# A change to a kernel

A Trainium2 kernel in raw Bass. Each change is traced through the code before it is run; then its result is given, and at the end why.

## The inputs

From the reference program:

~~~python
kernel_name = 'mk_adj_preln_d2_adj_r2_b6a19b'
~~~

The reference program's inputs, by name, type and shape:

~~~text
x: float32 [64, 128, 384]
adj: float32 [64, 128, 128]
L0_gnn_Wq: float32 [384, 384]
L0_gnn_Wk: float32 [384, 384]
L0_gnn_Wv: float32 [384, 384]
L0_gnn_bv: float32 [384]
L0_gnn_Wo: float32 [384, 384]
L0_gnn_bo: float32 [384]
L1_gnn_W_left: float32 [2, 384, 384]
L1_gnn_W_right: float32 [2, 384, 384]
L1_gnn_W_lin: float32 [2, 384, 384]
L1_gnn_b_lin: float32 [2, 384]
L1_gnn_ln_a: float32 [2, 384]
L1_gnn_ln_b: float32 [2, 384]
~~~

## The kernel

This version passes the check below. Parts that the changes do not touch are left out, as marked.

~~~python
from contextlib import ExitStack
import concourse.bass as bass
from concourse import mybir
ALU = mybir.AluOpType
ACT = mybir.ActivationFunctionType
F32 = mybir.dt.float32
F32R = mybir.dt.float32r
F16 = mybir.dt.float16
I32 = mybir.dt.int32
P = 128
H = 384
C = H // P
G = 2
T = G * P
NH = 12
D = H // NH
HC = P // D
DA = D + 1
HL = H + 2
L = 2
HI, LO = 0, 1
LN_EPS = 1e-5
GNN_EPS = 1e-3
SUM_EPS = 1e-10
# ... lines 25 to 31 stand in the diff
def w_right(l):
    return 5 + 3 * l
# ... lines 34 to 61 stand in the diff
    assert x_d.shape[1] == P and x_d.shape[2] == H and NG % 2 == 0
    with ExitStack() as ctx:
        def sb(name, shape, dt=F32):
# ... lines 65 to 76 stand in the diff
        lower = sb("lower", [P, P])
        bias_rows = sb("bias_rows", [P, H], F32R)
        pick = sb("pick", [P, 3, P], F32R)
        bo_all = sb("bo_all", [P, H])
        lna_all = sb("lna_all", [P, H])
        lnb_all = sb("lnb_all", [P, H])
        lna_col = sb("lna_col", [P, C])
        lnb_col = sb("lnb_col", [P, C])
        x_sb = sb("x_sb", [P, 2, G, H])
        adj_sb = sb("adj_sb", [P, 2, G, P])
# ... lines 87 to 89 left out
        q3 = sb("q3", [3 * D, NH, T], F16)
        k3 = sb("k3", [3 * D, NH, T], F16)
        v2 = sb("v2", [P, 2, G, NH, DA], F16)
        prob = sb("prob", [P, G, NH, P])
        pT = sb("pT", [P, 2, NH, P], F16)
        o_sb = sb("o_sb", [P, G, H])
        oT = sb("oT", [P, 2, C, P], F32R)
        x1 = sb("x1", [P, 2, G, H])
        rmax = sb("rmax", [P, G, NH])
        nmax = sb("nmax", [P, G, NH])
        row0 = sb("row0", [P, G, NH])
        rinv = sb("rinv", [P, G, NH])
# ... lines 102 to 104 left out
        hl = sb("hl", [P, 2, G, HL], F32R)
# ... lines 106 to 109 left out
        dT = sb("dT", [P, 2, G, P], F32R)
        c_sb = sb("c_sb", [P, G, H])
        mask = sb("mask", [P, G, 2, P])
        adjT = sb("adjT", [P, G, P])
        stats = {k: sb(f"stats_{k}", [P, G, 6]) for k in ("ln1", "ln2", "gnn")}
        mv = {k: sb(f"mv_{k}", [P, G, 2]) for k in ("ln1", "ln2", "gnn")}
        newton = {k: sb(f"newton_{k}", [P, 3, G]) for k in ("ln1", "ln2", "gnn")}
        inv = {k: sb(f"inv_{k}", [P, G]) for k in ("ln1", "ln2", "gnn")}
# ... lines 118 to 137 stand in the diff
        s_out = [sem("out0"), sem("out1")]
        hx_pick = work[:, 0:3 * P].rearrange("p (b q) -> p b q", b=3)
        ones_zeros = work[:, 3 * P:3 * P + 4 * G].rearrange("p (s g k) -> p s g k", s=2, g=G)
        def ge(eng, s, value):
# ... lines 142 to 175 stand in the diff
                    k = offset + ahead
                    if isinstance(first, int):
                        if 0 <= first + k < NG:
# ... lines 179 to 203 stand in the diff
                sp.dma_start(prob[:, m % 2, 0:C * C, :].rearrange("p (c a) b -> p c (a b)", c=C),
                             w_d[m].rearrange("(c p) o -> p c o", p=P)).then_inc(s_wload[m % 2], 16)
            def stack(dst, s, first, parts):
                for a in range(HC):
                    for r, part in enumerate(parts):
# ... lines 209 to 216 stand in the diff
                elif step == "a_qk2":
                    wait_drained(sp, "QK2", g)
                    stack(k3, s_k3, C, (HI, HI, LO))
                elif step == "b_ln1":
                    ge(sp, s_y, g + 1)
                    sp.dma_start(out_d[bass.ds(g * G, G), :, :].rearrange("g p h -> p g h"), x1[:, p, :, :]).then_inc(s_out[p], 16)
            walk(sp, run)
            for p in range(2):
                sp.wait_ge(s_out[p], 16 * (NG // 2))
        STACKED = 16 * 3 * HC
        @block.tensor
        def _(pe):
            def split_mm(out, pairs, first=True, last=True):
                n = 0
                for lhsT, rhs in pairs:
                    mm = pe.matmul(out, lhsT, rhs, start=(first and n == 0), stop=(last and n == len(pairs) - 1))
                    n += 1
                return mm
            def transposes(job, g, src, chunks):
                wait_bank(pe, job, g)
                for n, c in enumerate(chunks):
# ... lines 238 to 251 stand in the diff
                split_mm(bank(job)[:, 0:H], pairs).then_inc(full(job), 1)
            def run(step, g, p, n):
                if step == "a_t1":
                    ge(pe, s_xn1, g + 1)
                    transposes("T1a", g, xn1, (0, 1))
                    transposes("T1b", g, xn1, (2,))
                elif step[:4] == "a_qk":
                    k = int(step[4])
# ... lines 260 to 286 stand in the diff
                    ge(pe, s_exp, G * C * g + j * C + c + 1)
                    wait_bank(pe, job, g)
                    for a in range(HC):
                        mm = pe.transpose(bank(job)[:, a * P:(a + 1) * P], prob[:, j, c * HC + a, :], ident[:, :])
                    mm.then_inc(full(job), 1)
                elif step[:4] == "a_pv":
                    j = int(step[4])
                    job = f"PV{j}"
                    if j == 0:
                        wait_drained(pe, "V0", g)
                        wait_drained(pe, "V1", g)
# ... lines 298 to 300 left out
                    for h in range(NH):
                        for n, (a, b) in enumerate(PARTS):
                            mm = pe.matmul(bank(job)[:, h * DA:(h + 1) * DA], pT[:, a, h, :], v2[:, b, j, h, :],
                                           start=(h == 0 and n == 0), stop=(n == 2), skip_group_check=True)
                    mm.then_inc(full(job), 1)
                elif step[:4] == "a_ot":
                    j = int(step[4])
                    job = f"OT{j}"
                    wait_drained(pe, f"PV{j}", g)
                    wait_bank(pe, job, g)
                    for c in range(C):
                        mm = pe.transpose(bank(job)[:, c * P:(c + 1) * P], o_sb[:, j, c * P:(c + 1) * P], ident[:, :])
                    mm.then_inc(full(job), 1)
# ... lines 314 to 321 left out
                elif step == "b_at":
                    ge(pe, s_adjin[p], 16 * (n + 1))
                    wait_bank(pe, "AT", g)
                    for j in range(G):
                        mm = pe.transpose(bank("AT")[:, j * P:(j + 1) * P], adj_sb[:, p, j, :], ident[:, :])
                    mm.then_inc(full("AT"), 1)
                elif step[:3] == "b_n":
                    l, k = int(step[3]), int(step[4])
                    if k == 0 and l == 0:
                        wait_drained(pe, "T2a", g)
                        wait_drained(pe, "T2b", g)
                    if k == 0 and l == 1:
                        ge(pe, s_h1lo, g + 1)
                    outs = [(m(l), c) for m in (w_left, w_right) for c in range(C)][2 * k:2 * k + 2]
# ... lines 336 to 339 left out
                elif step[:3] == "b_u":
# ... lines 341 to 344 left out
                    wait_bank(pe, job, g)
                    for j in range(G):
                        tok = slice(j * P, (j + 1) * P)
                        mm = split_mm(bank(job)[:, j * 2 * P:(j + 1) * 2 * P],
# ... lines 349 to 361 stand in the diff
                    transposes("HTb", g, c_sb, (2,))
            pe.wait_ge(s_gconst, 1)
            walk(pe, run)
        @block.scalar
        def _(act):
            for m in range(NW):
                act.wait_ge(s_wload[m % 2], 16 * (m // 2 + 1))
# ... lines 369 to 382 stand in the diff
                    for j in range(G):
                        z = act.activation(xn1[:, j, :], x_sb[:, p, j, :], ACT.Relu, bias=shift["ln1"][:, j:j + 1], scale=inv["ln1"][:, j:j + 1])
                    z.then_inc(s_xn1, 1)
                elif step == "a_t1":
                    hi("T1a", g, hA[:, HI, 0:2, :], 2 * T, "p (c t) -> p c t", c=2)
                    hi("T1b", g, hA[:, HI, 2, :], T)
                elif step[:4] == "a_qk":
                    k = int(step[4])
                    hi(f"QK{k}", g, qk[:, HI, 2 * k:2 * k + 2, :], 2 * T, "p (c t) -> p c t", c=2)
                elif step[:3] == "a_v":
# ... lines 393 to 403 stand in the diff
                elif step[:4] == "a_ot":
# ... lines 405 to 410 stand in the diff
                    z.then_inc(s_xn2, 1)
                elif step == "a_t2":
                    hi("T2a", g, h0[:, HI, 0:2, :], 2 * T, "p (c t) -> p c t", c=2)
                    hi("T2b", g, h0[:, HI, 2, :], T)
                elif step == "b_at":
                    hi("AT", g, adjT[:, :, :], T, "p (g i) -> p g i", g=G)
# ... lines 417 to 420 left out
                elif step[:4] == "b_hl":
                    l, j = int(step[4]), int(step[5])
                    hi(f"HL{l}{j}", g, hl[:, HI, j, 0:H], H)
                elif step[:3] == "b_u":
                    l = int(step[3])
                    ge(act, s_w, L * g + l + 1)
                    act.activation(wu, wu, ACT.Exp, scale=1 / TEMPER).then_inc(s_e, 1)
# ... lines 428 to 441 stand in the diff
                    z.then_inc(s_z, 1)
                elif step == "b_ht":
                    for job, chunks in (("HTa", (0, 1)), ("HTb", (2,))):
                        wait_filled(act, job, g)
                        for n, c in enumerate(chunks):
                            r = act.activation(hx[:, c, :], bank(job)[:, n * T:(n + 1) * T], ACT.Relu, bias=lnb_col[:, c:c + 1], scale=lna_col[:, c:c + 1])
                        r.then_inc(free(job), 1)
            walk(act, run)
        @block.vector
        def _(dve):
            for m in range(NW):
                dve.wait_ge(s_whi, m + 1)
                dve.scalar_tensor_tensor(out=W[:, m, LO, :, :], in0=prob[:, m % 2, 0:C * C, :].rearrange("p (c a) b -> p c (a b)", c=C),
                                         scalar={WQ: Q_SCALE, WK: K_SCALE}.get(m, 1.0), in1=W[:, m, HI, :, :].bitcast(F32),
# ... lines 456 to 515 stand in the diff
                elif step[:4] == "a_qk":
                    k = int(step[4])
                    lo(f"QK{k}", g, qk[:, LO, 2 * k:2 * k + 2, :], qk[:, HI, 2 * k:2 * k + 2, :], 2 * T, "p (c t) -> p c t", c=2)
                elif step[:3] == "a_v":
# ... lines 520 to 539 stand in the diff
                    lo(f"P{j}{c}", g, pT[:, LO, hs, :], pT[:, HI, hs, :], HC * P, "p (h q) -> p h q", h=HC)
                elif step[:4] == "a_pv":
# ... lines 542 to 554 stand in the diff
                elif step[:4] == "a_ot":
                    j = int(step[4])
                    lo(f"OT{j}", g, oT[:, LO, :, :], oT[:, HI, :, :], H, "p (c q) -> p c q", c=C)
                elif step[:4] == "a_wo":
                    j = int(step[4])
                    job = f"WO{j}"
                    if j == 0:
                        ge(dve, s_xbo, g + 1)
                        ge(dve, s_out[p], 16 * n)
                    wait_filled(dve, job, g)
                    dve.tensor_tensor(x1[:, p, j, :], bank(job)[:, 0:H], x_sb[:, p, j, :], ALU.add).then_inc(free(job), 1)
# ... lines 566 to 572 stand in the diff
                elif step == "b_at":
                    wait_hi(dve, "AT", g)
                    dve.tensor_tensor(mask[:, :, 0, :], bank("AT")[:, 0:T].rearrange("p (g i) -> p g i", g=G),
                                      upper[:, :].unsqueeze(1).to_broadcast([P, G, P]), ALU.mult).then_inc(free("AT"), 1)
# ... lines 577 to 580 left out
                elif step[:4] == "b_hl":
                    l, j = int(step[4]), int(step[5])
                    lo(f"HL{l}{j}", g, hl[:, LO, j, 0:H], hl[:, HI, j, 0:H], H)
                elif step[:3] == "b_u":
                    l = int(step[3])
                    job = f"U{l}"
                    if l == 0:
                        wait_drained(dve, "AT", g)
                        ge(dve, s_mr, g + 1)
# ... lines 590 to 605 stand in the diff
                        dve.scalar_tensor_tensor(out=x1[:, p, :, :], in0=flat, scalar=0.0, in1=x1[:, p, :, :],
                                                 op0=ALU.max, op1=ALU.add).then_inc(s_y, 1)
                elif step == "b_ht":
# ... lines 609 to 625 stand in the diff
            pool.memset(upper[:, :], 1.0).then_inc(s_setup, 1)
            pool.memset(lower[:, :], 1.0).then_inc(s_setup, 1)
            pool.wait_ge(s_setup, 3)
# ... lines 629 to 634 left out
            pool.memset(v2[:, HI, :, :, D:DA], 1.0).then_inc(s_setup, 1)
            pool.memset(v2[:, LO, :, :, D:DA], 0.0).then_inc(s_setup, 1)
            pool.memset(ones_zeros, 0.0).then_inc(s_setup, 1)
# ... lines 638 to 643 stand in the diff
            for dst, src in ((bo_all[:, :], bo_d), (lna_all[:, :], lna_d[1]), (lnb_all[:, :], lnb_d[1])):
                pool.dma_start(dst, src.unsqueeze(0).to_broadcast([P, H])).then_inc(s_cload, 16)
            for dst, src in ((lna_col, lna_d[0]), (lnb_col, lnb_d[0])):
                for c in range(C):
                    pool.dma_start(dst[:, c:c + 1], src[c * P:(c + 1) * P].rearrange("(p a) -> p a", a=1)).then_inc(s_cload, 16)
# ... lines 649 to 656 left out
            def run(step, g, p, n):
                if step == "a_t1":
                    ge(pool, s_xn1, g + 1)
                    pool.tensor_tensor(x_sb[:, p, :, :], x_sb[:, p, :, :], bo_all[:, :].unsqueeze(1).to_broadcast([P, G, H]), ALU.add).then_inc(s_xbo, 1)
                elif step == "b_at":
                    wait_drained(pool, "AT", g)
                    if not (isinstance(g, int) and g == 0):
                        wait_drained(pool, "U1", g - 1)
                    pool.tensor_tensor(mask[:, :, 1, :], adj_sb[:, p, :, :], lower[:, :].unsqueeze(1).to_broadcast([P, G, P]), ALU.mult).then_inc(s_mr, 1)
                elif step[:3] == "b_u":
                    l = int(step[3])
                    wait_drained(pool, f"U{l}", g)
                    pool.tensor_tensor(wu, tu[:, :, 0, :], tu[:, :, 1, :], ALU.add).then_inc(s_w, 1)
                    ge(pool, s_e, L * g + l + 1)
                    pool.tensor_tensor(wu, wu, adjT[:, :, :], ALU.mult).then_inc(s_d, 1)
                    ge(pool, s_dhi, L * g + l + 1)
                    pool.tensor_tensor(dT[:, LO, :, :], wu, dT[:, HI, :, :].bitcast(F32), ALU.subtract).then_inc(s_dlo, 1)
                elif step == "b_ht":
                    ge(pool, s_h1hi, g + 1)
                    pool.tensor_tensor(h1[:, LO, :, :], hx, h1[:, HI, :, :].bitcast(F32), ALU.subtract).then_inc(s_h1lo, 1)
                elif step == "b_ln1":
                    ge(pool, s_z, L * g + 2)
                    pool.tensor_tensor(c_sb[:, :, :], c_sb[:, :, :], lna_all[:, :].unsqueeze(1).to_broadcast([P, G, H]), ALU.mult).then_inc(s_za, 1)
                    ge(pool, s_za, g + 1)
                    pool.tensor_tensor(c_sb[:, :, :], c_sb[:, :, :], lnb_all[:, :].unsqueeze(1).to_broadcast([P, G, H]), ALU.add).then_inc(s_zb, 1)
# ... lines 682 to 703 left out
~~~

## The check

Each version is built for the chip and then run in the instruction-level simulator with its race detector on. The run must end, and the outputs must be finite and agree with the reference within bounds. A version can fail by a data race, a semaphore race, a deadlock, NaN or inf, wrong values, a read of memory that it has not written, or a refusal by the build. The simulator fills memory that was never written with NaN and refuses most reads of bytes that still belong to an earlier tile.

## Change 1, to the kernel above

~~~diff
--- before.py
+++ after.py
@@ -25,7 +25,7 @@
 Q_SCALE = H ** -0.5 / 2 * 8
 K_SCALE = 1 / 8
 TEMPER = H ** 0.5
-RSQRT_MAGIC = 1597463007.0
+TINY = 1e-30
 WQ, WK, WV, WO = range(4)
 def w_left(l):
     return 4 + 3 * l
@@ -34,28 +34,26 @@
 def w_lin(l):
     return 6 + 3 * l
 NW = 4 + 3 * L
-A_JOBS = ["T1a", "T1b", "QK0", "QK1", "QK2", "V0", "V1", "S00", "S01", "S02", "S10", "S11", "S12",
-          "P00", "P01", "P02", "PV0", "OT0", "WO0", "P10", "P11", "P12", "PV1", "OT1", "WO1",
-          "T2a", "T2b"]
-B_JOBS = ["AT", "N00", "N01", "N02", "HL00", "HL01", "U0", "C00", "C01", "HTa", "HTb",
-          "N10", "N11", "N12", "HL10", "HL11", "U1", "C10", "C11"]
-A_BANKS = 5
-B_BANKS = 3
-A_HI = [j for j in A_JOBS if j[0] != "S" and j[:2] not in ("PV", "WO")]
-B_HI = [j for j in B_JOBS if j[0] in "NA" or j[:2] == "HL"]
+RINGS = {
+    "a_head": (3, ["T1a", "T1b", "QK0", "QK1", "QK2", "V0", "V1", "S00", "S01", "S02", "S10", "S11", "S12"]),
+    "a_tail": (3, ["P00", "P01", "P02", "PV0", "OT0", "WO0", "P10", "P11", "P12", "PV1", "OT1", "WO1", "T2a", "T2b"]),
+    "b": (2, ["AT", "N00", "N01", "N02", "U0", "HL00", "HL01", "C00", "C01", "HTa", "HTb",
+              "N10", "N11", "N12", "U1", "HL10", "HL11", "C10", "C11"]),
+}
+HI_JOBS = {
+    "a_head": ["T1a", "T1b", "QK0", "QK1", "QK2", "V0", "V1"],
+    "a_tail": ["P00", "P01", "P02", "OT0", "P10", "P11", "P12", "OT1", "T2a", "T2b"],
+    "b": ["AT", "N00", "N01", "N02", "HL00", "HL01", "N10", "N11", "N12", "HL10", "HL11"],
+}
 ORDER = [
-    ("a_ln1", 1), ("b_at", 0), ("b_n00", 0), ("b_n01", 0), ("a_t1", 1), ("b_n02", 0),
-    ("a_qk0", 1), ("b_hl00", 0), ("a_qk1", 1), ("b_hl01", 0), ("a_qk2", 1), ("b_u0", 0),
-    ("a_v0", 1), ("a_v1", 1), ("b_c00", 0), ("b_c01", 0), ("b_ln0", 0),
-    ("a_s00", 1), ("a_s01", 1), ("a_s02", 1), ("b_ht", 0), ("a_s10", 1), ("a_s11", 1), ("a_s12", 1),
-    ("a_p00", 1), ("a_p01", 1), ("a_p02", 1), ("a_pv0", 1), ("b_n10", 0), ("a_ot0", 1),
-    ("b_n11", 0), ("a_wo0", 1), ("a_p10", 1), ("a_p11", 1), ("a_p12", 1), ("b_n12", 0),
-    ("a_pv1", 1), ("b_hl10", 0), ("a_ot1", 1), ("b_hl11", 0), ("a_wo1", 1), ("b_u1", 0),
-    ("a_ln2", 1), ("b_c10", 0), ("b_c11", 0), ("b_ln1", 0), ("a_t2", 1),
+    ("b_at", 0), ("ld_adj", 2), ("b_n00", 0), ("a_p00", 1), ("a_p01", 1), ("a_p02", 1), ("b_n01", 0), ("a_pv0", 1),
+    ("b_n02", 0), ("a_ot0", 1), ("b_u0", 0), ("a_p10", 1), ("a_p11", 1), ("a_p12", 1), ("a_wo0", 1),
+    ("b_hl00", 0), ("a_pv1", 1), ("b_hl01", 0), ("a_ln1", 2), ("b_c0", 0), ("b_ln0", 0),
+    ("a_ot1", 1), ("a_t1", 2), ("a_wo1", 1), ("ld_x", 3), ("a_qk0", 2), ("a_ln2", 1), ("a_qk1", 2), ("a_qk2", 2), ("b_ht", 0),
+    ("a_v0", 2), ("a_t2", 1), ("a_v1", 2), ("b_n10", 0), ("b_n11", 0), ("b_n12", 0), ("b_u1", 0),
+    ("a_s0", 2), ("b_hl10", 0), ("a_s1", 2), ("b_hl11", 0), ("b_c1", 0), ("b_ln1", 0),
 ]
 CONST_LOADS = 2 + 3 + 2 * C
-LINKS_A = 2 * (2 + 2 + 9 + 1) + 4 * G
-LINKS_B = L * (2 + 2 + 9 + 3) + L * G
 AHEAD = max(ahead for _, ahead in ORDER)
 def build(nc, x_d, adj_d, w_d, bias_d, bo_d, lna_d, lnb_d, out_d):
     NG = x_d.shape[0] // G
@@ -65,12 +63,10 @@
             return ctx.enter_context(nc.sbuf_tensor(name, shape, dt))
         def sem(name):
             return ctx.enter_context(nc.semaphore(name))
-        banks_a = [ctx.enter_context(nc.psum_tensor(f"bank_a{i}", [P, 512], F32)) for i in range(A_BANKS)]
-        banks_b = [ctx.enter_context(nc.psum_tensor(f"bank_b{i}", [P, 512], F32)) for i in range(B_BANKS)]
-        full_a = [sem(f"full_a{i}") for i in range(A_BANKS)]
-        free_a = [sem(f"free_a{i}") for i in range(A_BANKS)]
-        full_b = [sem(f"full_b{i}") for i in range(B_BANKS)]
-        free_b = [sem(f"free_b{i}") for i in range(B_BANKS)]
+        banks = {r: [ctx.enter_context(nc.psum_tensor(f"bank_{r}{i}", [P, 512], F32)) for i in range(n)] for r, (n, _) in RINGS.items()}
+        full_sems = {r: [sem(f"full_{r}{i}") for i in range(n)] for r, (n, _) in RINGS.items()}
+        free_sems = {r: [sem(f"free_{r}{i}") for i in range(n)] for r, (n, _) in RINGS.items()}
+        hi_sems = {r: sem(f"hi_{r}") for r in RINGS}
         W = sb("weights", [P, NW, 2, C, H], F32R)
         ident = sb("ident", [P, P])
         upper = sb("upper", [P, P])
@@ -118,20 +114,24 @@
         shift = {k: sb(f"shift_{k}", [P, G]) for k in ("ln1", "ln2", "gnn")}
         sums = sb("sums", [P, G])
         rsum = sb("rsum", [P, G])
-        carrier = sb("carrier", [P, 1])
+        eps_cols = sb("eps_cols", [P, 2])
+        eps_col = {LN_EPS: eps_cols[:, 0:1], TINY: eps_cols[:, 1:2]}
+        carrier = sb("carrier", [P, 3 + G * C])
         s_wload = [sem("wload0"), sem("wload1")]
         s_setup = sem("setup")
+        s_setup_dve = sem("setup_vector")
         s_carrier = sem("carrier")
+        s_eps = sem("eps")
         s_whi, s_wlo, s_const, s_cload, s_gconst = (sem(n) for n in ("w_hi", "w_lo", "consts", "const_load", "gp_consts"))
         s_xin = [sem("x_in0"), sem("x_in1")]
         s_adjin = [sem("adj_in0"), sem("adj_in1")]
-        s_chain_a = sem("vector_chain_a")
         s_ln1, s_xn1, s_ln2, s_xn2, s_xbo = (sem(n) for n in ("ln1_stats", "xn1", "ln2_stats", "xn2", "x_plus_bo"))
-        s_hi_a = sem("hi_a")
         s_q3, s_k3 = sem("q3_in"), sem("k3_in")
         s_max, s_exp = sem("row_max"), sem("exps")
-        s_chain_b = sem("vector_chain_b")
-        s_hi_b = sem("hi_b")
+        chain = {k: sem(f"chain_{k}") for k in ("ln1", "ln2", "gnn", "pv", "sum")}
+        s_var = {k: sem(f"var_{k}") for k in ("ln1", "ln2", "gnn")}
+        s_ln = {k: sem(f"log_{k}") for k in ("ln1", "ln2", "gnn")}
+        s_guess = {k: sem(f"guess_{k}") for k in ("ln1", "ln2", "gnn")}
         s_mr, s_w, s_e, s_d, s_dhi, s_dlo = (sem(n) for n in ("mask_right", "u_sum", "exp_u", "delta", "delta_hi", "delta_lo"))
         s_rsum, s_lnb, s_z, s_h1hi, s_h1lo = (sem(n) for n in ("row_sum_inv", "gnn_stats", "normed", "h1_hi", "h1_lo"))
         s_za, s_zb, s_y = sem("scaled"), sem("shifted"), sem("result")
@@ -142,34 +142,34 @@
             if isinstance(value, int) and value <= 0:
                 return
             eng.wait_ge(s, value)
-        def ring(job, stage):
-            jobs, n = (A_JOBS, A_BANKS) if stage == "a" else (B_JOBS, B_BANKS)
-            at = jobs.index(job)
-            uses = len(range(at % n, len(jobs), n))
-            return at % n, at // n, uses
-        def stage_of(job):
-            return "a" if job in A_JOBS else "b"
+        def ring(job):
+            for r, (n, jobs) in RINGS.items():
+                if job in jobs:
+                    at = jobs.index(job)
+                    return r, at % n, at // n, len(range(at % n, len(jobs), n))
         def bank(job):
-            s = stage_of(job)
-            return (banks_a if s == "a" else banks_b)[ring(job, s)[0]]
+            r, at, _, _ = ring(job)
+            return banks[r][at]
         def full(job):
-            s = stage_of(job)
-            return (full_a if s == "a" else full_b)[ring(job, s)[0]]
+            r, at, _, _ = ring(job)
+            return full_sems[r][at]
         def free(job):
-            s = stage_of(job)
-            return (free_a if s == "a" else free_b)[ring(job, s)[0]]
+            r, at, _, _ = ring(job)
+            return free_sems[r][at]
         def wait_filled(eng, job, g):
-            _, at, uses = ring(job, stage_of(job))
-            ge(eng, full(job), uses * g + at + 1)
+            _, _, before, uses = ring(job)
+            ge(eng, full(job), uses * g + before + 1)
         def wait_drained(eng, job, g):
-            _, at, uses = ring(job, stage_of(job))
-            ge(eng, free(job), uses * g + at + 1)
+            _, _, before, uses = ring(job)
+            ge(eng, free(job), uses * g + before + 1)
         def wait_bank(eng, job, g):
-            _, at, uses = ring(job, stage_of(job))
-            ge(eng, free(job), uses * g + at)
+            _, _, before, uses = ring(job)
+            ge(eng, free(job), uses * g + before)
+        def hi_sem(job):
+            return hi_sems[ring(job)[0]]
         def wait_hi(eng, job, g):
-            jobs, s = (A_HI, s_hi_a) if stage_of(job) == "a" else (B_HI, s_hi_b)
-            ge(eng, s, len(jobs) * g + jobs.index(job) + 1)
+            jobs = HI_JOBS[ring(job)[0]]
+            ge(eng, hi_sem(job), len(jobs) * g + jobs.index(job) + 1)
         def walk(eng, run):
             def half(first, offset):
                 for step, ahead in ORDER:
@@ -179,25 +179,19 @@
                             run(step, first + k, (first + k) % 2, (first + k) // 2)
                     else:
                         run(step, first * 2 + k, k % 2, first + k // 2)
-            for h in range(-AHEAD, 2):
+            first = 1
+            last = (NG - AHEAD) // 2
+            for h in range(-AHEAD, 2 * first):
                 half(h, 0)
-            with eng.Fori(1, NG // 2 - 1) as pair:
+            with eng.Fori(first, last) as pair:
                 half(pair, 0)
                 half(pair, 1)
-            for h in range(NG - 2, NG):
+            for h in range(2 * last, NG):
                 half(h, 0)
         PARTS = [(HI, HI), (HI, LO), (LO, HI)]
         block = ctx.enter_context(nc.Block())
         @block.sync
         def _(sp):
-            def load(g, p):
-                if isinstance(g, int) and g >= NG:
-                    return
-                wait_drained(sp, "WO1", g - 2)
-                sp.dma_start(x_sb[:, p, :, :], x_d[bass.ds(g * G, G), :, :].rearrange("g p h -> p g h")).then_inc(s_xin[p], 16)
-                ge(sp, s_mr, g - 1)
-                sp.dma_start(adj_sb[:, p, :, :], adj_d[bass.ds(g * G, G), :, :].rearrange("g p h -> p g h")).then_inc(s_adjin[p], 16)
-            load(0, 0)
             for m in range(NW):
                 if m >= 2:
                     sp.wait_ge(s_wlo, m - 1)
@@ -209,8 +203,12 @@
                         sp.dma_start(dst[D * r:D * r + D, a:NH:HC, :],
                                      qk[D * a:D * a + D, part, first:first + C, :]).then_inc(s, 16)
             def run(step, g, p, n):
-                if step == "a_ln1":
-                    load(g + 1, 1 - p)
+                if step == "ld_x":
+                    wait_drained(sp, "WO1", g - 2)
+                    sp.dma_start(x_sb[:, p, :, :], x_d[bass.ds(g * G, G), :, :].rearrange("g p h -> p g h")).then_inc(s_xin[p], 16)
+                elif step == "ld_adj":
+                    ge(sp, s_mr, g - 1)
+                    sp.dma_start(adj_sb[:, p, :, :], adj_d[bass.ds(g * G, G), :, :].rearrange("g p h -> p g h")).then_inc(s_adjin[p], 16)
                 elif step == "a_qk1":
                     wait_drained(sp, "QK1", g)
                     stack(q3, s_q3, 0, (HI, LO, HI))
@@ -238,14 +236,19 @@
                     for j in range(G):
                         mm = pe.transpose(bank(job)[:, n * T + j * P:n * T + (j + 1) * P], src[:, j, c * P:(c + 1) * P], ident[:, :])
                 mm.then_inc(full(job), 1)
+            def need(m, g):
+                if isinstance(g, int) and g == 0:
+                    pe.wait_ge(s_wlo, m + 1)
             def project(job, g, outs, h):
                 wait_bank(pe, job, g)
+                need(max(m for m, _ in outs), g)
                 for n, (m, o) in enumerate(outs):
                     mm = split_mm(bank(job)[:, n * T:(n + 1) * T],
                                   [(W[:, m, a, c, o * P:(o + 1) * P], h[:, b, c, :]) for c in range(C) for a, b in PARTS])
                 mm.then_inc(full(job), 1)
             def rows(job, g, m, h, j, bias=None):
                 wait_bank(pe, job, g)
+                need(m, g)
                 pairs = [(h[:, a, c, j * P:(j + 1) * P], W[:, m, b, c, :]) for c in range(C) for a, b in PARTS]
                 if bias is not None:
                     pairs.append((pick[:, bias, :], bias_rows[:, :]))
@@ -260,27 +263,25 @@
                     if k == 0:
                         wait_drained(pe, "T1a", g)
                         wait_drained(pe, "T1b", g)
-                    if k == 0 and isinstance(g, int) and g == 0:
-                        pe.wait_ge(s_wlo, WK + 1)
                     outs = [(WQ, 0), (WQ, 1), (WQ, 2), (WK, 0), (WK, 1), (WK, 2)][2 * k:2 * k + 2]
                     project(f"QK{k}", g, outs, hA)
                 elif step[:3] == "a_v":
                     j = int(step[3])
                     if isinstance(g, int) and g == 0:
-                        pe.wait_ge(s_wlo, NW)
                         pe.wait_ge(s_const, 1)
                     rows(f"V{j}", g, WV, hA, j, bias=0)
                 elif step[:3] == "a_s":
-                    j, c = int(step[3]), int(step[4])
-                    job = f"S{j}{c}"
-                    if j == 0 and c == 0:
+                    j = int(step[3])
+                    if j == 0:
                         ge(pe, s_q3, STACKED * (g + 1))
                         ge(pe, s_k3, STACKED * (g + 1))
-                    wait_bank(pe, job, g)
-                    for a in range(HC):
-                        h = c * HC + a
-                        mm = pe.matmul(bank(job)[:, a * P:(a + 1) * P], q3[:, h, j * P:(j + 1) * P], k3[:, h, j * P:(j + 1) * P], start=True, stop=True)
-                    mm.then_inc(full(job), 1)
+                    for c in range(C):
+                        job = f"S{j}{c}"
+                        wait_bank(pe, job, g)
+                        for a in range(HC):
+                            h = c * HC + a
+                            mm = pe.matmul(bank(job)[:, a * P:(a + 1) * P], q3[:, h, j * P:(j + 1) * P], k3[:, h, j * P:(j + 1) * P], start=True, stop=True)
+                        mm.then_inc(full(job), 1)
                 elif step[:3] == "a_p" and step[3] != "v":
                     j, c = int(step[3]), int(step[4])
                     job = f"P{j}{c}"
@@ -349,13 +350,13 @@
                                       [(h[:, a, c, tok], n2[:, b, :, c, tok]) for c in range(C) for a, b in PARTS])
                     mm.then_inc(full(job), 1)
                 elif step[:3] == "b_c":
-                    l, j = int(step[3]), int(step[4])
-                    job = f"C{l}{j}"
-                    if j == 0:
-                        ge(pe, s_dlo, L * g + l + 1)
-                    wait_drained(pe, f"HL{l}{j}", g)
-                    wait_bank(pe, job, g)
-                    split_mm(bank(job)[:, 0:HL], [(dT[:, a, j, :], hl[:, b, j, :]) for a, b in PARTS]).then_inc(full(job), 1)
+                    l = int(step[3])
+                    ge(pe, s_dlo, L * g + l + 1)
+                    for j in range(G):
+                        job = f"C{l}{j}"
+                        wait_drained(pe, f"HL{l}{j}", g)
+                        wait_bank(pe, job, g)
+                        split_mm(bank(job)[:, 0:HL], [(dT[:, a, j, :], hl[:, b, j, :]) for a, b in PARTS]).then_inc(full(job), 1)
                 elif step == "b_ht":
                     ge(pe, s_z, L * g + 1)
                     transposes("HTa", g, c_sb, (0, 1))
@@ -369,14 +370,21 @@
                 act.activation(W[:, m, HI, :, :], prob[:, m % 2, 0:C * C, :].rearrange("p (c a) b -> p c (a b)", c=C), ACT.Copy,
                                scale={WQ: Q_SCALE, WK: K_SCALE}.get(m, 1.0)).then_inc(s_whi, 1)
             act.wait_ge(s_cload, 16 * CONST_LOADS)
+            act.wait_ge(s_eps, 2)
             def hi(job, grp, out, cols, pattern=None, **kw):
                 wait_filled(act, job, grp)
                 src = bank(job)[:, 0:cols]
                 if pattern:
                     src = src.rearrange(pattern, **kw)
-                act.activation(out, src, ACT.Copy).then_inc(s_hi_a if stage_of(job) == "a" else s_hi_b, 1)
+                act.activation(out, src, ACT.Copy).then_inc(hi_sem(job), 1)
+            def guess(k, g, scale, eps, turn=0, turns=1):
+                ge(act, s_var[k], turns * g + turn + 1)
+                act.activation(newton[k][:, 0, :], mv[k][:, :, 1], ACT.Ln, bias=eps_col[eps], scale=scale).then_inc(s_ln[k], 1)
+                ge(act, s_ln[k], turns * g + turn + 1)
+                act.activation(newton[k][:, 1, :], newton[k][:, 0, :], ACT.Exp, scale=-0.5).then_inc(s_guess[k], 1)
             def run(step, g, p, n):
                 if step == "a_ln1":
+                    guess("ln1", g, 1.0, LN_EPS)
                     ge(act, s_ln1, g + 1)
                     ge(act, s_q3, STACKED * g)
                     ge(act, s_k3, STACKED * g)
@@ -393,11 +401,12 @@
                     j = int(step[3])
                     hi(f"V{j}", g, v2[:, HI, j, :, 0:D], H, "p (h d) -> p h d", h=NH)
                 elif step[:3] == "a_s":
-                    j, c = int(step[3]), int(step[4])
-                    ge(act, s_max, G * C * g + j * C + c + 1)
-                    for h in range(c * HC, (c + 1) * HC):
-                        e = act.activation(prob[:, j, h, :], prob[:, j, h, :], ACT.Exp, bias=nmax[:, j, h:h + 1], scale=2.0)
-                    e.then_inc(s_exp, 1)
+                    j = int(step[3])
+                    for c in range(C):
+                        ge(act, s_max, G * C * g + j * C + c + 1)
+                        for h in range(c * HC, (c + 1) * HC):
+                            e = act.activation(prob[:, j, h, :], prob[:, j, h, :], ACT.Exp, bias=nmax[:, j, h:h + 1], scale=2.0)
+                        e.then_inc(s_exp, 1)
                 elif step[:3] == "a_p" and step[3] != "v":
                     j, c = int(step[3]), int(step[4])
                     hi(f"P{j}{c}", g, pT[:, HI, c * HC:(c + 1) * HC, :], HC * P, "p (h q) -> p h q", h=HC)
@@ -405,6 +414,7 @@
                     j = int(step[4])
                     hi(f"OT{j}", g, oT[:, HI, :, :], H, "p (c q) -> p c q", c=C)
                 elif step == "a_ln2":
+                    guess("ln2", g, 1.0, LN_EPS)
                     ge(act, s_ln2, g + 1)
                     for j in range(G):
                         z = act.activation(o_sb[:, j, :], x1[:, p, j, :], ACT.Relu, bias=shift["ln2"][:, j:j + 1], scale=inv["ln2"][:, j:j + 1])
@@ -428,14 +438,16 @@
                     ge(act, s_d, L * g + l + 1)
                     act.activation(dT[:, HI, :, :], wu, ACT.Copy).then_inc(s_dhi, 1)
                 elif step[:3] == "b_c":
-                    l, j = int(step[3]), int(step[4])
-                    job = f"C{l}{j}"
-                    ge(act, s_rsum, L * G * g + G * l + j + 1)
+                    l = int(step[3])
                     if l == 0:
                         ge(act, s_y, g)
-                    act.activation(c_sb[:, j, :], bank(job)[:, 0:H], ACT.Copy, scale=rsum[:, j:j + 1]).then_inc(free(job), 1)
+                    ge(act, s_rsum, L * g + l + 1)
+                    for j in range(G):
+                        job = f"C{l}{j}"
+                        act.activation(c_sb[:, j, :], bank(job)[:, 0:H], ACT.Copy, scale=rsum[:, j:j + 1]).then_inc(free(job), 1)
                 elif step[:4] == "b_ln":
                     l = int(step[4])
+                    guess("gnn", g, H / (H - 1), TINY, turn=l, turns=L)
                     ge(act, s_lnb, L * g + l + 1)
                     for j in range(G):
                         z = act.activation(c_sb[:, j, :], c_sb[:, j, :], ACT.Identity, bias=shift["gnn"][:, j:j + 1], scale=inv["gnn"][:, j:j + 1])
@@ -456,60 +468,53 @@
                                          op0=ALU.mult, op1=ALU.subtract).then_inc(s_wlo, 1)
             dve.wait_ge(s_cload, 16 * CONST_LOADS)
             dve.wait_ge(s_gconst, 2)
-            dve.tensor_copy(bias_rows[:, :], o_sb[:, 0, :]).then_inc(s_chain_a, 1)
-            dve.wait_ge(s_chain_a, 1)
-            dve.tensor_tensor(o_sb[32:64, 1, :], o_sb[32:64, 0, :], bias_rows[32:64, :].bitcast(F32), ALU.subtract).then_inc(s_chain_a, 1)
-            dve.wait_ge(s_chain_a, 2)
-            dve.tensor_copy(bias_rows[32:64, :], o_sb[32:64, 1, :]).then_inc(s_chain_a, 1)
-            dve.tensor_copy(pick[:, :, :], hx_pick).then_inc(s_chain_a, 1)
-            dve.tensor_copy(hl[:, :, :, H:HL], ones_zeros).then_inc(s_chain_a, 1)
-            dve.wait_ge(s_chain_a, 5)
+            dve.tensor_copy(bias_rows[:, :], o_sb[:, 0, :]).then_inc(s_setup_dve, 1)
+            dve.wait_ge(s_setup_dve, 1)
+            dve.tensor_tensor(o_sb[32:64, 1, :], o_sb[32:64, 0, :], bias_rows[32:64, :].bitcast(F32), ALU.subtract).then_inc(s_setup_dve, 1)
+            dve.wait_ge(s_setup_dve, 2)
+            dve.tensor_copy(bias_rows[32:64, :], o_sb[32:64, 1, :]).then_inc(s_setup_dve, 1)
+            dve.tensor_copy(pick[:, :, :], hx_pick).then_inc(s_setup_dve, 1)
+            dve.tensor_copy(hl[:, :, :, H:HL], ones_zeros).then_inc(s_setup_dve, 1)
+            dve.wait_ge(s_setup_dve, 5)
             dve.engine_nop().then_inc(s_const, 1)
-            SETUP_LINKS = 5
-            links = {"a": [0, LINKS_A, SETUP_LINKS, s_chain_a], "b": [0, LINKS_B, 0, s_chain_b]}
-            def link(ins, stage, g):
-                k = links[stage]
-                k[0] += 1
-                ins.then_inc(k[3], 1)
-                dve.wait_ge(k[3], k[1] * g + k[0] + k[2])
-            def take_wait():
-                dve.memset(carrier[:, :], 0.0).then_inc(s_carrier, 1)
+            place = {}
+            def link(ins, k, g, count):
+                place[k] = place.get(k, 0) % count + 1
+                ins.then_inc(chain[k], 1)
+                dve.wait_ge(chain[k], count * g + place[k])
+            def take_wait(at):
+                dve.memset(carrier[:, at:at + 1], 0.0).then_inc(s_carrier, 1)
             def lo(job, grp, out, hi_part, cols, pattern=None, **kw):
                 wait_hi(dve, job, grp)
                 src = bank(job)[:, 0:cols]
                 if pattern:
                     src = src.rearrange(pattern, **kw)
                 dve.tensor_tensor(out, src, hi_part if hi_part.dtype == F16 else hi_part.bitcast(F32), ALU.subtract).then_inc(free(job), 1)
-            def norm_scales(k, g, stage, src, ddof_eps, done):
+            def mean_var(k, g, src, links):
                 for j in range(G):
                     st = dve.bn_stats(stats[k][:, j, :], src(j))
-                link(st, stage, g)
-                take_wait()
+                link(st, k, g, links)
+                take_wait(("ln1", "ln2", "gnn").index(k))
                 for j in range(G):
                     ag = dve.bn_aggr(mv[k][:, j, :], stats[k][:, j, :])
-                link(ag, stage, g)
-                v, y, t = newton[k][:, 0, :], newton[k][:, 1, :], newton[k][:, 2, :]
-                var, mean = mv[k][:, :, 1], mv[k][:, :, 0]
-                if ddof_eps is None:
-                    link(dve.tensor_scalar(v, var, LN_EPS, None, ALU.add), stage, g)
-                else:
-                    link(dve.tensor_scalar(v, var, H / (H - 1), None, ALU.mult), stage, g)
-                link(dve.tensor_scalar(y.bitcast(I32), v.bitcast(I32), -0.5, RSQRT_MAGIC, ALU.mult, ALU.add), stage, g)
-                for _ in range(3):
-                    link(dve.tensor_tensor(t, y, y, ALU.mult), stage, g)
-                    link(dve.scalar_tensor_tensor(out=t, in0=t, scalar=-0.5, in1=v, op0=ALU.mult, op1=ALU.mult), stage, g)
-                    link(dve.scalar_tensor_tensor(out=y, in0=t, scalar=1.5, in1=y, op0=ALU.add, op1=ALU.mult), stage, g)
-                if ddof_eps is None:
-                    link(dve.tensor_copy(inv[k][:, :], y), stage, g)
-                else:
-                    link(dve.tensor_tensor(t, y, v, ALU.mult), stage, g)
-                    link(dve.tensor_scalar(t, t, ddof_eps, None, ALU.add), stage, g)
-                    link(dve.reciprocal(inv[k][:, :], t), stage, g)
-                dve.scalar_tensor_tensor(out=shift[k][:, :], in0=mean, scalar=-1.0, in1=inv[k][:, :], op0=ALU.mult, op1=ALU.mult).then_inc(done, 1)
+                ag.then_inc(s_var[k], 1)
+            def refine(k, g, op, value, links):
+                y, t, var = newton[k][:, 1, :], newton[k][:, 2, :], mv[k][:, :, 1]
+                link(dve.scalar_tensor_tensor(out=t, in0=y, scalar=-0.5, in1=y, op0=ALU.mult, op1=ALU.mult), k, g, links)
+                link(dve.scalar_tensor_tensor(out=t, in0=var, scalar=value, in1=t, op0=op, op1=ALU.mult), k, g, links)
+                link(dve.scalar_tensor_tensor(out=inv[k][:, :], in0=t, scalar=1.5, in1=y, op0=ALU.add, op1=ALU.mult), k, g, links)
+            def shifted(k, done):
+                dve.scalar_tensor_tensor(out=shift[k][:, :], in0=mv[k][:, :, 0], scalar=-1.0, in1=inv[k][:, :],
+                                         op0=ALU.mult, op1=ALU.mult).then_inc(done, 1)
+            LN_LINKS = 1 + 3
+            GNN_LINKS = L * (1 + 3 + 3)
             def run(step, g, p, n):
                 if step == "a_ln1":
                     ge(dve, s_xin[p], 16 * (n + 1))
-                    norm_scales("ln1", g, "a", lambda j: x_sb[:, p, j, :], None, s_ln1)
+                    mean_var("ln1", g, lambda j: x_sb[:, p, j, :], LN_LINKS)
+                    ge(dve, s_guess["ln1"], g + 1)
+                    refine("ln1", g, ALU.add, LN_EPS, LN_LINKS)
+                    shifted("ln1", s_ln1)
                 elif step == "a_t1":
                     lo("T1a", g, hA[:, LO, 0:2, :], hA[:, HI, 0:2, :], 2 * T, "p (c t) -> p c t", c=2)
                     lo("T1b", g, hA[:, LO, 2, :], hA[:, HI, 2, :], T)
@@ -520,20 +525,25 @@
                     j = int(step[3])
                     lo(f"V{j}", g, v2[:, LO, j, :, 0:D], v2[:, HI, j, :, 0:D], H, "p (h d) -> p h d", h=NH)
                 elif step[:3] == "a_s":
-                    j, c = int(step[3]), int(step[4])
-                    job = f"S{j}{c}"
-                    if j == 0 and c == 0:
+                    j = int(step[3])
+                    if j == 0:
                         ge(dve, s_adjin[p], 16 * (n + 1))
-                    wait_filled(dve, job, g)
-                    take_wait()
-                    for a in range(HC):
-                        h = c * HC + a
-                        r = dve.tensor_tensor_reduce(prob[:, j, h, :], bank(job)[:, a * P:(a + 1) * P], adj_sb[:, p, j, :],
-                                                     1.0, -3.0e38, ALU.add, ALU.max, rmax[:, j, h:h + 1])
-                    r.then_inc(free(job), 1)
-                    wait_drained(dve, job, g)
-                    hs = slice(c * HC, (c + 1) * HC)
-                    dve.tensor_scalar(nmax[:, j, hs], rmax[:, j, hs], -2.0, None, ALU.mult).then_inc(s_max, 1)
+                    def negate(c):
+                        wait_drained(dve, f"S{j}{c}", g)
+                        hs = slice(c * HC, (c + 1) * HC)
+                        dve.tensor_scalar(nmax[:, j, hs], rmax[:, j, hs], -2.0, None, ALU.mult).then_inc(s_max, 1)
+                    for c in range(C):
+                        job = f"S{j}{c}"
+                        wait_filled(dve, job, g)
+                        take_wait(3 + j * C + c)
+                        for a in range(HC):
+                            h = c * HC + a
+                            r = dve.tensor_tensor_reduce(prob[:, j, h, :], bank(job)[:, a * P:(a + 1) * P], adj_sb[:, p, j, :],
+                                                         1.0, -3.0e38, ALU.add, ALU.max, rmax[:, j, h:h + 1])
+                        r.then_inc(free(job), 1)
+                        if c:
+                            negate(c - 1)
+                    negate(C - 1)
                 elif step[:3] == "a_p" and step[3] != "v":
                     j, c = int(step[3]), int(step[4])
                     hs = slice(c * HC, (c + 1) * HC)
@@ -542,13 +552,13 @@
                     j = int(step[4])
                     job = f"PV{j}"
                     pv = bank(job)[:, 0:NH * DA].rearrange("p (h d) -> p h d", d=DA)
-                    link(dve.tensor_scalar(row0[:, j, :], rmax[:, j, :], 0.0, None, ALU.is_equal), "a", g)
+                    link(dve.tensor_scalar(row0[:, j, :], rmax[:, j, :], 0.0, None, ALU.is_equal), "pv", g, G * 3)
                     wait_filled(dve, job, g)
-                    link(dve.scalar_tensor_tensor(out=row0[:, j, :], in0=pv[:, :, D], scalar=float(P), in1=row0[:, j, :],
-                                                  op0=ALU.is_equal, op1=ALU.mult), "a", g)
-                    link(dve.reciprocal(rinv[:, j, :], pv[:, :, D]), "a", g)
+                    dve.scalar_tensor_tensor(out=row0[:, j, :], in0=pv[:, :, D], scalar=float(P), in1=row0[:, j, :],
+                                             op0=ALU.is_equal, op1=ALU.mult)
+                    link(dve.reciprocal(rinv[:, j, :], pv[:, :, D]), "pv", g, G * 3)
                     link(dve.scalar_tensor_tensor(out=rinv[:, j, :], in0=row0[:, j, :], scalar=-1.0, in1=rinv[:, j, :],
-                                                  op0=ALU.add, op1=ALU.mult), "a", g)
+                                                  op0=ALU.add, op1=ALU.mult), "pv", g, G * 3)
                     dve.scalar_tensor_tensor(out=o_sb[:, j, :].rearrange("p (h d) -> p h d", h=NH), in0=pv[:, :, 0:D], scalar=-1.0,
                                              in1=rinv[:, j, :].unsqueeze(2).to_broadcast([P, NH, D]),
                                              op0=ALU.mult, op1=ALU.mult).then_inc(free(job), 1)
@@ -566,7 +576,10 @@
                 elif step == "a_ln2":
                     wait_drained(dve, "WO0", g)
                     wait_drained(dve, "WO1", g)
-                    norm_scales("ln2", g, "a", lambda j: x1[:, p, j, :], None, s_ln2)
+                    mean_var("ln2", g, lambda j: x1[:, p, j, :], LN_LINKS)
+                    ge(dve, s_guess["ln2"], g + 1)
+                    refine("ln2", g, ALU.add, LN_EPS, LN_LINKS)
+                    shifted("ln2", s_ln2)
                 elif step == "a_t2":
                     lo("T2a", g, h0[:, LO, 0:2, :], h0[:, HI, 0:2, :], 2 * T, "p (c t) -> p c t", c=2)
                     lo("T2b", g, h0[:, LO, 2, :], h0[:, HI, 2, :], T)
@@ -590,16 +603,25 @@
                     wait_filled(dve, job, g)
                     dve.tensor_tensor(tu, bank(job)[:, :].rearrange("p (g s i) -> p g s i", g=G, s=2), mask[:, :, :, :], ALU.mult).then_inc(free(job), 1)
                 elif step[:3] == "b_c":
-                    l, j = int(step[3]), int(step[4])
-                    job = f"C{l}{j}"
-                    wait_filled(dve, job, g)
-                    link(dve.tensor_scalar(sums[:, j:j + 1], bank(job)[:, H:H + 1], SUM_EPS, None, ALU.add), "b", g)
-                    dve.reciprocal(rsum[:, j:j + 1], sums[:, j:j + 1]).then_inc(s_rsum, 1)
+                    l = int(step[3])
+                    for j in range(G):
+                        wait_filled(dve, f"C{l}{j}", g)
+                        q = dve.tensor_scalar(sums[:, j:j + 1], bank(f"C{l}{j}")[:, H:H + 1], SUM_EPS, None, ALU.add)
+                    link(q, "sum", g, L)
+                    dve.reciprocal(rsum[:, :], sums[:, :]).then_inc(s_rsum, 1)
                 elif step[:4] == "b_ln":
                     l = int(step[4])
                     for j in range(G):
                         wait_drained(dve, f"C{l}{j}", g)
-                    norm_scales("gnn", g, "b", lambda j: c_sb[:, j, :], GNN_EPS, s_lnb)
+                    mean_var("gnn", g, lambda j: c_sb[:, j, :], GNN_LINKS)
+                    ge(dve, s_guess["gnn"], L * g + l + 1)
+                    refine("gnn", g, ALU.mult, H / (H - 1), GNN_LINKS)
+                    t = newton["gnn"][:, 2, :]
+                    link(dve.scalar_tensor_tensor(out=t, in0=mv["gnn"][:, :, 1], scalar=H / (H - 1), in1=inv["gnn"][:, :],
+                                                  op0=ALU.mult, op1=ALU.mult), "gnn", g, GNN_LINKS)
+                    link(dve.tensor_scalar(t, t, GNN_EPS, None, ALU.add), "gnn", g, GNN_LINKS)
+                    link(dve.reciprocal(inv["gnn"][:, :], t), "gnn", g, GNN_LINKS)
+                    shifted("gnn", s_lnb)
                     if l == 1:
                         ge(dve, s_zb, g + 1)
                         flat = c_sb[:, :, :]
@@ -609,17 +631,7 @@
                     wait_drained(dve, "HTa", g)
                     wait_drained(dve, "HTb", g)
                     dve.tensor_copy(h1[:, HI, :, :], hx).then_inc(s_h1hi, 1)
-            def walk_run(step, g, p, n):
-                if step == "a_ln1":
-                    links["a"][0] = 0
-                if step == "b_at":
-                    links["b"][0] = 0
-                run(step, g, p, n)
-                if step == "a_t2":
-                    assert links["a"][0] == LINKS_A, links
-                if step == "b_ln1":
-                    assert links["b"][0] == LINKS_B, links
-            walk(dve, walk_run)
+            walk(dve, run)
         @block.gpsimd
         def _(pool):
             pool.memset(ident[:, :], 0.0).then_inc(s_setup, 1)
@@ -638,6 +650,8 @@
             pool.memset(hx_pick, 0.0).then_inc(s_setup, 1)
             pool.memset(o_sb[:, 0, :], 0.0).then_inc(s_setup, 1)
             pool.wait_ge(s_setup, 10)
+            for eps, col in eps_col.items():
+                pool.memset(col, eps).then_inc(s_eps, 1)
             pool.memset(ones_zeros[:, HI, :, 0:1], 1.0).then_inc(s_setup, 1)
             for r in (0, 32):
                 pool.dma_start(o_sb[r:r + 3, 0, :], bias_d).then_inc(s_cload, 16)
~~~

### Trace

1. Hunks in order.
- Constants: `RSQRT_MAGIC` goes, `TINY` comes. `A_JOBS`/`B_JOBS` become `RINGS` (3 + 3 + 2 banks) and `HI_JOBS`. `ORDER` is re-timed with offsets 0 to 3, and `ld_x` and `ld_adj` become steps.
- Allocation: bank, full, free and hi objects are made per ring. `eps_cols`, a wider `carrier`, and `chain`, `s_var`, `s_ln`, `s_guess` are new.
- Helpers: `ring` returns the ring name, bank, earlier uses and uses per graph pair. `walk` has new bounds.
- sync: `load` is split in two.
- tensor: `need` gates weights; `a_s` and `b_c` are merged over c and j.
- scalar: `guess` computes rsqrt as Ln then Exp; `a_s` and `b_c` loop.
- vector: `link` counts per chain; `mean_var`, `refine`, `shifted` are new; `a_s` is pipelined with `negate`; one link goes in `a_pv`; `b_c` is batched.
- gpsimd: two memsets fill `eps_cols`.

2. `walk`. `AHEAD` is 3, so the prologue is h = -3..1, the loop is pair = 1..(NG-3)//2 - 1, and the tail starts at 2*last. For NG = 10, last = 3: the loop covers h = 2..5 and the tail 6..9. The largest dynamic g is 5 + 3 = 8, below NG. For h = -3 only `ld_x` runs, with g = 0. For h = -2 the offset-2 steps run g = 0 and `ld_x` runs g = 1. For h = -1 the offset-1 steps run g = 0. The bounds close.

3. PSUM total. 3 + 3 + 2 tensors of [P, 512] F32 are eight 2 KiB banks, which the Trainium skill's PSUM page gives as all a partition has. This fits exactly, as 5 + 3 did.

4. New operands. `eps_col` entries are [P, 1] SBUF slices used as an ACT bias. Writer: `pool.memset(col, eps).then_inc(s_eps, 1)` twice; reader gate: `act.wait_ge(s_eps, 2)`. That is written before read. `newton[k][:, 0, :]` is written by Ln, then read by Exp after `ge(act, s_ln[k], ...)`. `refine` reads `newton[k][:, 1, :]` after `s_guess`. The input `mv[k][:, :, 1]` is gated by `s_var`, which `ag.then_inc(s_var[k], 1)` raises. Legal and ordered.

5. Does `link` keep its counts? ln1 has 1 link in `mean_var` and 3 in `refine`, and `LN_LINKS` is 4. gnn has 7 per layer, 14 for L = 2, and `GNN_LINKS` is 14. pv has 3 per j and the count is G * 3 = 6. sum has one per layer and the count is L = 2. `place` returns to 1 after each full g, and every chain's steps of one g lie within one half, so the dynamic loop sees the same positions. The counts agree.

6. Does the lost link in `a_pv` expose `row0`? The unlinked op writes `row0`; the reciprocal follows it and its link is awaited before `row0` is read. The Trainium skill's PSUM page calls the VectorE queue strict FIFO, and its VectorE page says one intervening DVE op removes the stale read. Here there is both an intervening op and a wait on its completion.

7. Ring order, since `wait_bank` demands that earlier list entries on the same bank be drained. The tensor engine must therefore issue jobs in list order.
- a_head: `a_t1, a_qk0, a_qk1, a_qk2, a_v0, a_v1, a_s0, a_s1`, all offset 2, match T1a..S12.
- b: `b_at, b_n00, b_n01, b_n02, b_u0, b_hl00, b_hl01, b_c0, b_ht, b_n10...b_u1, b_hl10, b_hl11, b_c1` match the list, in which U0 now precedes HL00.
- a_tail, list: P00 P01 P02 PV0 OT0 WO0 P10 P11 P12 PV1 OT1 WO1 T2a T2b. `ORDER`: `a_p00 a_p01 a_p02 a_pv0 a_ot0 a_p10 a_p11 a_p12 a_wo0 a_pv1 a_ot1 a_wo1 a_t2`. WO0 stands before P10 in the list and after P12 in the walk. Does a bank depend on that?

8. Banks of a_tail, index mod 3. Bank 0: P00, PV0, P10, PV1, T2a. Bank 1: P01, OT0, P11, OT1, T2b. Bank 2: P02 (index 2), WO0 (5), P12 (8), WO1 (11). So `ring("P12")` gives bank 2, 8 // 3 = 2 earlier uses, 4 uses per g. In the P step the tensor engine runs `wait_bank(pe, job, g)`, which is `ge(eng, free(job), uses * g + before)`: for g = 0 it waits for `free_a_tail2 >= 2`.

9. Who raises `free_a_tail2`? P02 by `lo(...)` in the vector step `a_p02`, to 1. The next is WO0, by `dve.tensor_tensor(x1[:, p, j, :], bank(job)[:, 0:H], ...).then_inc(free(job), 1)` in step `a_wo0`. P12's and WO1's own drains are the others, and neither can precede P12's fill.

10. Can the vector engine reach `a_wo0` first? Its program walks the same `ORDER`, so it must first pass `lo("P12", ...)` in `a_p12`. That begins with `wait_hi(dve, "P12", 0)`: position 6 in `HI_JOBS["a_tail"]`, hence `hi_a_tail >= 7`. The seventh increment is ACT's `hi("P12", ...)`, which starts with `wait_filled`: `full_a_tail2 >= 0 + 2 + 1 = 3`. Only tensor jobs of bank 2 raise that semaphore; P02 gave 1, and P12's own increment lies behind the wait of step 8.

11. Could the left-out tensor lines issue WO0 earlier? Those lines hold the tensor side of `a_wo`, but it does not matter: even if WO0 filled the bank, its drain is the printed vector instruction, which sits behind P12's `lo`. Filling WO0 would lift `full_a_tail2` to 2, still below 3. The cycle is tensor P12 → vector WO0 → vector P12 → scalar P12 → tensor P12. It needs no particular timing.

12. Is the point reached? In half h = -2, g = 0 passes LN1, T1, QK, V and S. In h = -1, P00, P01, P02 use empty banks. PV0 waits for P00 to drain, OT0 for P01. P10 waits for `free_a_tail0 >= 2`, met by P00 and PV0. P11 waits for P01 and OT0, whose steps precede it on all engines. The first blocked wait in this ring is P12's.

13. Does something fail before it? `need` waits on `s_wlo`, raised in the vector weight loop before any walk step; the weight loads on sync also precede its walk. `prob` staging is read by ACT and by vector; the vector `a_s` writes come after its own `s_whi` waits, which cover ACT's reads, and after its `s_setup_dve` waits on later vector instructions, which cover its own. In `a_s`, `negate` waits on `wait_drained` before reading `rmax`. `take_wait(at)` writes a separate column per wait, 0..2 and 3..8, inside `[P, 3 + G * C]` = 9 columns. `ld_adj` for g = 0 precedes `a_s0` and is awaited by `s_adjin`. Nothing fails in the first half-passes.

14. Other places. `ld_x` waits for WO1 of g - 2 to drain, which guards the x slot it overwrites. `b_c` reads both C banks before draining either; C00 is on bank 1 and C01 on bank 0, so both can be full at once. These close.

15. Weighing. One certain fault stands: the a_tail ring lists WO0 ahead of P10 while the walk issues it after P12, on a three-bank ring where P12 reuses WO0's bank. The forecast is that the run stops on graph pair 0, in half h = -1, with tensor, scalar and vector engines waiting on one another.

Verdict before the run: it deadlocks (chance of passing: 2 in 100).

### Result

The version deadlocked.

~~~text
DeadlockException: Deadlock detected!
simulate(): machine quiescent with 31 timeline(s) still parked — deadlock:
  core 0 I-101: parked on SemWait { wait: SyncWait { sync_type: semaphore, id: 113, ant_name: Some("free_a_tail2"), wait_mode: sem_ge_imm, wait_value: Some(4), wait_reg: None }, receive_overhead_ns: 0 }
  core 0 I-4868: parked on SemWait { wait: SyncWait { sync_type: semaphore, id: 105, ant_name: Some("full_a_tail2"), wait_mode: sem_ge_imm, wait_value: Some(3), wait_reg: None }, receive_overhead_ns: 8 }
  core 0 I-602: parked on SemWait { wait: SyncWait { sync_type: semaphore, id: 113, ant_name: Some("free_a_tail2"), wait_mode: sem_ge_imm, wait_value: Some(2), wait_reg: None }, receive_overhead_ns: 29 }
  core 0 I-6195: parked on SemWait { wait: SyncWait { sync_type: semaphore, id: 117, ant_name: Some("hi_a_tail"), wait_mode: sem_ge_imm, wait_value: Some(7), wait_reg: None }, receive_overhead_ns: 7 }
[cut]
~~~

## Trying a fix

Steps 7 to 10 found it: I-602 is tensor's P12 wait, `free_a_tail2` >= 2; I-4868 scalar's, `full_a_tail2` >= 3; I-6195 vector's, `hi_a_tail` >= 7. `RINGS["a_tail"]` must list WO0 after P12, as the new `ORDER` issues it; moving the step would undo the re-timing.

~~~diff
--- before.py
+++ after.py
@@ -37,5 +37,5 @@
 RINGS = {
     "a_head": (3, ["T1a", "T1b", "QK0", "QK1", "QK2", "V0", "V1", "S00", "S01", "S02", "S10", "S11", "S12"]),
-    "a_tail": (3, ["P00", "P01", "P02", "PV0", "OT0", "WO0", "P10", "P11", "P12", "PV1", "OT1", "WO1", "T2a", "T2b"]),
+    "a_tail": (3, ["P00", "P01", "P02", "PV0", "OT0", "P10", "P11", "P12", "WO0", "PV1", "OT1", "WO1", "T2a", "T2b"]),
     "b": (2, ["AT", "N00", "N01", "N02", "U0", "HL00", "HL01", "C00", "C01", "HTa", "HTb",
               "N10", "N11", "N12", "U1", "HL10", "HL11", "C10", "C11"]),
~~~

P10, P11, P12 and WO0 now sit on banks 2, 0, 1 and 2; their predecessors P02, PV0, OT0 and P10 are all drained by earlier steps. All three rings then follow `ORDER`, and `HI_JOBS` already does. Bank totals and the uses per bank stay the same, so WO1's count of 4 stands. What remains is a race in the deeper overlap, above all over left-out buffers that may share memory; the printed lifetimes close, so a pass is likely. Chance of passing: 83 in 100.

The patched version passed the check.

The run confirms that the cycle on the `a_tail` ring is gone and that no second fault hid behind it in the simulator; the patched version was not run on a chip. The patch cures the fault by giving the banks in the order in which the steps take them. It adds no wait and gives up no part of the change. The try's "must list WO0 after P12" is too strong: by the wait counts, WO0 between P11 and P12 would also do (not run), since WO0 would then follow OT0 on bank 1 and P12 would follow P10 on bank 2. The `a_head` and `b` lists already follow `ORDER`, so no other printed place needs mending.

## Why change 1 failed

The rule is the code's own: `ring` counts a job's earlier uses of its bank by list position, so a bank's jobs must be walked in their list order. The kernel before the change kept it, since `ORDER` walked `a_wo0` before `a_p10`, as `A_JOBS` had them.

A chip would hang too (not run): the Trainium skill's page on debugging hangs names unsatisfiable semaphore waits as a cause.

The trace in hindsight. The forecast before the first run was right, and steps 8 to 10 decided it: the waits that they work out are those that the message prints, and its remaining value, 4, fits the knock-on wait of `ld_x` for WO1 of g = 0. Step 7 put the rule too strictly when it said that the tensor engine must issue all jobs in list order: the bank waits ask for that order only among the jobs of one bank, which is what step 8 then checked. Step 11 met the left-out tensor side of `a_wo` and rightly showed that the printed vector drain suffices. The result bears out step 12, that the bank 2 wait is reached. The deadlock left open what steps 4 to 6 and 14 closed; the patched version, which changes only the ring list, supports them in the simulator.

To carry over. When jobs take banks from a ring by list position and engines walk a separate order list, compare the two job by job on each bank after either list is changed.
